# A change to a kernel

A Trainium2 kernel in raw Bass for eight cores. Each change is traced through the code before it is run; then its result is given, and at the end why.

## The inputs

From the reference program:

~~~python
kernel_name = 'mk_macaron_d1_jaxref_1024_28f417'
def setup_inputs(seed: int = 0):
    np.random.seed(seed)
    _w = jnp.asarray
    def _L0_attn_setup():
        import jax, jax.numpy as jnp
        import numpy as np
        D_MODEL = 1024
        NUM_HEADS = 16
        HEAD_DIM = D_MODEL // NUM_HEADS
        MAX_SEQ_LEN = 2048
        def _rope_tables(seq_len, head_dim):
            inv_freq = 1.0 / 10000.0 ** (jnp.arange(0, head_dim, 2, dtype=jnp.float32) / head_dim)
            pos = jnp.arange(seq_len, dtype=jnp.float32)
            freqs = jnp.einsum('i,j->ij', pos, inv_freq)
            return (jnp.cos(freqs), jnp.sin(freqs))
        def _apply_rope(x, cos_half, sin_half):
            x_even = x[..., ::2]
            x_odd = x[..., 1::2]
            rot_even = x_even * cos_half - x_odd * sin_half
            rot_odd = x_even * sin_half + x_odd * cos_half
            return jnp.stack([rot_even, rot_odd], axis=-1).reshape(x.shape)
        key = jax.random.key(seed)
        ks = jax.random.split(key, 9)
        B, S = (2, 2048)
        glorot = lambda k: jax.random.normal(k, (D_MODEL, D_MODEL), dtype=jnp.float32) * (1.0 / np.sqrt(D_MODEL))
        return {'x': jax.random.normal(ks[0], (B, S, D_MODEL), dtype=jnp.float32), 'wq': glorot(ks[1]), 'bq': jnp.zeros((D_MODEL,), jnp.float32), 'wk': glorot(ks[2]), 'bk': jnp.zeros((D_MODEL,), jnp.float32), 'wv': glorot(ks[3]), 'bv': jnp.zeros((D_MODEL,), jnp.float32), 'wo': glorot(ks[4]), 'bo': jnp.zeros((D_MODEL,), jnp.float32)}
    _L0_attn_in = _L0_attn_setup()
    def _L0_ffn_setup():
        import jax, jax.numpy as jnp
        import numpy as np
        NUM_EXPERTS = 8
        EXPERT_CAPACITY = 2.0
        DIM = 1024
        HIDDEN_DIM = 4096
        key = jax.random.key(seed)
        k_x, k_g, k_w1, k_w2 = jax.random.split(key, 4)
        n, t, d, f, e = (8, 1024, DIM, HIDDEN_DIM, NUM_EXPERTS)
        x = jax.random.normal(k_x, (n, t, d), dtype=jnp.float32)
        gate_w = jax.random.normal(k_g, (e, d), dtype=jnp.float32) * 0.02
        w1 = jax.random.normal(k_w1, (e, d, f), dtype=jnp.float32) * 0.02
        w2 = jax.random.normal(k_w2, (e, f, d), dtype=jnp.float32) * 0.02
        return {'x': x, 'gate_w': gate_w, 'w1': w1, 'w2': w2}
    _L0_ffn_in = _L0_ffn_setup()
    _d = {
        "L0_attn_x": _L0_attn_in["x"],
        "L0_attn_wq": _L0_attn_in["wq"],
        "L0_attn_bq": _L0_attn_in["bq"],
        "L0_attn_wk": _L0_attn_in["wk"],
        "L0_attn_bk": _L0_attn_in["bk"],
        "L0_attn_wv": _L0_attn_in["wv"],
        "L0_attn_bv": _L0_attn_in["bv"],
        "L0_attn_wo": _L0_attn_in["wo"],
        "L0_attn_bo": _L0_attn_in["bo"],
        "L0_ffn_gate_w": _L0_ffn_in["gate_w"],
        "L0_ffn_w1": _L0_ffn_in["w1"],
        "L0_ffn_w2": _L0_ffn_in["w2"],
    }
    _x0 = _d["L0_attn_x"]
    _d["L0_attn_x"] = jax.random.normal(jax.random.fold_in(jax.random.key(seed), 1), (8, 4096, 1024), dtype=_x0.dtype)
    del _x0
    return _d
~~~

## The kernel

This version passes the check below. Parts that the changes do not touch are left out, as marked.

~~~python
import numpy as np
from contextlib import ExitStack
from itertools import chain, count
import concourse.bass as bass
import concourse.mybir as mybir
from concourse.bass import IndirectOffsetOnAxis
from concourse.bass_utils import run_bass_kernel_spmd
F32 = mybir.dt.float32
BF16 = mybir.dt.bfloat16
U32 = mybir.dt.uint32
I32 = mybir.dt.int32
ALU = mybir.AluOpType
AF = mybir.ActivationFunctionType
AX = mybir.AxisListType.X
S_LEN, D, H, DH, E, FF = 4096, 1024, 16, 64, 8, 4096
NT = S_LEN // 128
NCORES = 8
CAP = 1024
SEARCH = 15
def host_consts():
    c = {}
    c["ident"] = np.eye(128, dtype=np.float32)
    c["identf"] = np.eye(128, dtype=np.float32)
    k2 = np.arange(128)
    same = k2[:, None] % 8 == k2[None, :] % 8
    c["blk"] = same.astype(np.float32)
    c["tri"] = (same & (k2[:, None] < k2[None, :])).astype(np.float32)
    c["iota128"] = np.broadcast_to(np.arange(128, dtype=np.float32), (128, 128)).copy()
    c["iota8"] = np.broadcast_to(np.arange(8, dtype=np.float32), (128, 8)).copy()
    masks = np.zeros((128, 4 * SEARCH), np.uint32)
    for it in range(SEARCH):
        for j in range(4):
            masks[:, 4 * it + j] = j << (28 - 2 * it)
    c["masks"] = masks
    tokval = np.zeros((128, NT, E, 2), np.float32)
    tokval[..., 0] = np.arange(NT)[None, :, None]
    tokval[..., 1] = np.arange(128)[:, None, None]
# ... lines 38 to 43 stand in the diff
    c["cos_t"] = np.cos(freqs).astype(np.float32)
    c["sin_t"] = np.sin(freqs).astype(np.float32)
    return c
CONST_SPECS = {
    "ident": ([128, 128], F32, BF16), "identf": ([128, 128], F32, F32),
    "blk": ([128, 128], F32, BF16), "tri": ([128, 128], F32, BF16),
# ... lines 50 to 55 stand in the diff
    "_ldx0": 128, "_ldx1": 128, "_ldx2": 128, "_ldx3": 128, "_xst0": 176, "_xst1": 176, "_xst2": 160,
    "_var": 32, "_sd": 32, "_xn": 32, "_trD": 32, "_trE": 32, "_gts": 32,
    "_sx": 1, "_ex": 1, "_pr": 1, "_prT": 1, "_cn": 15, "_ct": 15, "_rt": 1, "_of": 1, "_ps": 1, "_pT": 1,
    "_lA": 16, "_lM": 16, "_ls": 8, "_vals": 1, "_ga0": 128, "_ga1": 128, "_ga2": 128, "_ga3": 128, "_ga4": 128, "_ga5": 128, "_ga6": 128, "_ga7": 128,
    "_xiD": 8, "_xiE": 8, "_xt": 896,
    "_hp": 256, "_gel": 256, "_yp": 128, "_yev": 128,
    "_sca0": 512, "_sca1": 512, "_sca2": 512, "_sca3": 512,
    "_w1l0": 352, "_w1l1": 352, "_w1l2": 336, "_w1l3": 336, "_w1l4": 336, "_w1l5": 336,
    "_w2A": 1024, "_w2B": 1024,
}
ATTN_SEMS = (
    "_wq", "_wk", "_wv", "_wo", "_bl", "_xl0", "_xl1", "_xl2", "_cs0", "_cs1", "_xn", "_axD",
    "_axE0", "_axE1", "_axE2", "_axE3", "_axE4", "_axE5", "_rt", "_vone", "_rp", "_vr", "_xt0", "_xt1", "_qt0", "_qt1", "_kt0", "_kt1", "_ks0", "_ks1", "_vs0", "_vs1", "_kl0", "_kl1", "_vl0", "_vl1",
    "_qk", "_ex", "_pv", "_mk", "_oE", "_rS0", "_rS1", "_rc", "_rd0", "_rd1", "_bc", "_nm",
    "_xr0", "_xr1", "_x2v", "_xs0", "_xs1", "_n2", "_ns0", "_ns1", "_nt0", "_nt1", "_gs", "_st", "_sd", "_rb",
)
NP = 4
def pair_steps(c):
    return 4 * (c + 1)
def first_step(gp):
    c, p = gp // 8, gp % 8
    return 16 * c * (c + 1) + p * pair_steps(c)
def stream(c):
    ca, co = c + 1, c - 1
    if c == 7:
        yield from (("apply", 22, 0), ("stats", 23, 0), ("pause", 0, 0), ("root", 23, 0), ("gate", 22, 0),
                    ("apply", 23, 0), ("pause", 0, 0), ("pause", 0, 0), ("gate", 23, 0))
    if c < 7:
        for j in range(4):
            t = {0: 4 * co - 2, 3: 4 * co}.get(j, -1)
            for part in range(6):
# ... lines 87 to 162 left out
def build_program():
# ... lines 164 to 176 left out
    cdram["tokval"] = nc.dram_tensor("c_tokval", [128, NT * E * 2], F32, kind="ExternalInput").ap()
# ... lines 178 to 181 left out
    kT_d = nc.dram_tensor("kT_d", [8, 128, S_LEN], BF16, kind="Internal").ap()
    v_d = nc.dram_tensor("v_d", [8, 128, NT, 130], BF16, kind="Internal").ap()
# ... lines 184 to 186 left out
    def semaphores(stage, names):
        return {n: es.enter_context(nc.semaphore(stage + n)) for n in names}
    G = semaphores("", ("c_ld", "c_ldg", "wbf"))
    csb = {}
    for k, (sh, dt, sbdt) in CONST_SPECS.items():
        csb[k] = es.enter_context(nc.sbuf_tensor("s_" + k, sh, sbdt))
    csb["gateT"] = es.enter_context(nc.sbuf_tensor("s_gateT", [128, 64], BF16))
    def _(sync):
        for k, (sh, dt, sbdt) in CONST_SPECS.items():
            if sbdt == dt:
                sync.dma_start(out=csb[k][:], in_=cdram[k]).then_inc(G["c_ld"], 16)
    block.sync(_)
    def _(gp):
        for k, (sh, dt, sbdt) in CONST_SPECS.items():
            if sbdt != dt:
                gp.dma_start(out=csb[k][:], in_=cdram[k]).then_inc(G["c_ldg"], 16)
        gp.dma_start(out=csb["gateT"][:].rearrange("p (c e) -> p c e", c=8),
# ... lines 204 to 209 left out
    def emit_ffn(t, run, S, src, target, copy_in, fence, scored):
        ffn = ExitStack()
        sb = lambda name, sh, dt: ffn.enter_context(nc.sbuf_tensor(t + name, sh, dt))
        ps = lambda name, sh, dt: ffn.enter_context(nc.psum_tensor(t + name, sh, dt))
        at = {name: run * per_run for name, per_run in FFN_COUNTS.items()}
        def wait_stage(eng):
            for sem, value in fence:
                eng.wait_ge(sem, value)
# ... lines 218 to 233 left out
        vals4 = vals[:].rearrange("p (i e v) -> p i e v", i=NT, e=E)
# ... lines 235 to 237 left out
        xnb = [sbe(f"_xn{i}", [128, D], BF16) for i in range(3)]
# ... lines 239 to 243 left out
        mx = sbe("_mx", [128, NT], F32)
        sm = sbe("_sm", [128, NT], F32)
# ... lines 246 to 280 left out
        def _(sync):
            wait_stage(sync)
            for i in range(0 if scored else NT):
                if i >= 4:
                    sync.wait_ge(S["_xn"], at["_xn"] + i - 3)
# ... lines 286 to 289 left out
            for k in range(NT if scored else NT - 4, NT):
                sync.wait_ge(S["_xn"], at["_xn"] + k + 1)
# ... lines 292 to 304 left out
        def _(s):
            wait_stage(s)
            s.wait_ge(G["c_ld"], C_LD)
            for i in range(0 if scored else NT + 1):
                if i < NT:
                    s.wait_ge(S["_var"], at["_var"] + i + 1)
                    s.activation(out=sd[i % 2][:], in_=mv[i % 2][:, 1:2], func=AF.Sqrt, bias=csb["eps"][:]).then_inc(S["_sd"], 1)
                if i >= 1:
# ... lines 313 to 316 left out
                    s.copy(out=xnT[k % 2][:], in_=ln_tr[k % 2]).then_inc(S["_trE"], 1)
            s.activation(out=sd[0][:], in_=csb["eps"][:], func=AF.Exp)
            s.wait_ge(S["_sx"], at["_sx"] + 1)
            s.activation(out=prob[:], in_=prob[:], func=AF.Exp).then_inc(S["_ex"], 1)
        block.scalar(_)
        def _(v):
# ... lines 323 to 326 left out
            for i in range(0 if scored else NT + 1):
                if i < NT:
# ... lines 329 to 336 left out
                if i >= 1:
# ... lines 338 to 346 left out
                    v.drain().then_inc(S["_xn"], 1)
            if not scored:
                v.wait_ge(S["_gts"], at["_gts"] + NT)
            sc3 = (scores[:] if scored else score).rearrange("p (i e) -> p i e", e=E)
# ... lines 351 to 353 left out
            v.tensor_tensor(out=pr3, in0=sc3, in1=mx[:].unsqueeze(2).to_broadcast([128, NT, E]), op=ALU.subtract)
            v.drain().then_inc(S["_sx"], 1)
            v.wait_ge(S["_ex"], at["_ex"] + 1)
# ... lines 357 to 360 left out
            v.tensor_tensor(out=pr3, in0=pr3, in1=mx[:].unsqueeze(2).to_broadcast([128, NT, E]), op=ALU.mult)
# ... lines 362 to 364 left out
            v.tensor_copy(cand[:], csb["masks"][:, 0:4])
            for it in range(SEARCH):
# ... lines 367 to 371 left out
                step = csb["masks"][:, 4 * (it + 1):4 * (it + 2)] if it + 1 < SEARCH else csb["masks"][:, 0:1].to_broadcast([128, 4])
# ... lines 373 to 433 left out
        def _(tn):
# ... lines 435 to 437 left out
            for i in range(0 if scored else NT + 1):
                if i < NT:
                    tn.wait_ge(S["_xn"], at["_xn"] + i + 1)
                    if i >= 2:
                        tn.wait_ge(S["_trE"], at["_trE"] + i - 1)
                    for dc in range(8):
                        inst = tn.transpose(ln_tr[i % 2][:, dc * 128:(dc + 1) * 128], xnb[i % 3][:, dc * 128:(dc + 1) * 128], csb["ident"][:])
                    inst.then_inc(S["_trD"], 1)
                if i >= 1:
                    k = i - 1
                    tn.wait_ge(S["_trE"], at["_trE"] + k + 1)
                    for dc in range(8):
                        inst = tn.matmul(score[:, k * 8:(k + 1) * 8], xnT[k % 2][:, dc * 128:(dc + 1) * 128],
                                         csb["gateT"][:, dc * 8:(dc + 1) * 8], start=(dc == 0), stop=(dc == 7))
                    inst.then_inc(S["_gts"], 1)
            tn.wait_ge(S["_pr"], at["_pr"] + 1)
            for hi in range(2):
                inst = tn.transpose(tr_ps.ap()[:, hi * 128:(hi + 1) * 128], prob[:, hi * 128:(hi + 1) * 128], csb["identf"][:])
            inst.then_inc(S["_prT"], 1)
            for it in range(SEARCH):
                tn.wait_ge(S["_cn"], at["_cn"] + it + 1)
                tn.matmul(count, csb["blk"][:], cnt[:], start=True, stop=True).then_inc(S["_ct"], 1)
            tn.wait_ge(S["_rt"], at["_rt"] + 1)
            tn.matmul(offset[:, 0:4], csb["tri"][:], tot[:], start=True, stop=True)
            tn.matmul(offset[:, 4:8], csb["blk"][:], tot[:], start=True, stop=True).then_inc(S["_of"], 1)
            tn.wait_ge(S["_ps"], at["_ps"] + 1)
            for hi in range(2):
                inst = tn.transpose(tr_ps.ap()[:, hi * 128:(hi + 1) * 128], sgt[:, hi * 128:(hi + 1) * 128], csb["identf"][:])
            inst.then_inc(S["_pT"], 1)
        block.tensor(_)
        def _(gp):
            def load_w1(n):
                gp.dma_start(out=w1sb[n % 6][:], in_=w1[n]).then_inc(S[f"_w1l{n % 6}"], 16)
            def load_w2(half, e, k):
                gp.dma_start(out=w2sb[half][:, k * 2048:(k + 1) * 2048], in_=w2[16 * e + 8 * half + k]).then_inc(S["_w2A" if half == 0 else "_w2B"], 16)
            def gather(e):
                gp.wait_ge(S["_ls"], at["_ls"] + e + 1)
                if e == 1:
                    gp.wait_ge(S["_xiD"], at["_xiD"] + 8)
                elif e >= 2:
                    gp.wait_ge(S["_xt"], at["_xt"] + 128 * (e - 1))
                for j in range(8):
                    gp.indirect_dma_start(out=xin_st[:, j * D:(j + 1) * D], out_offset=None, in_=xn_sp,
                                          in_offset=IndirectOffsetOnAxis(ap=idx[e % 2][:, j:j + 1], axis=0)).then_inc(S[f"_ga{j}"], 16)
            def scatter(e, half, j):
                n = 16 * e + 8 * half + j
                gp.wait_ge(S["_yev"], at["_yev"] + n + 1)
                if half == 0 and j == 0:
                    if e >= 1:
                        for s4 in range(4):
                            gp.wait_ge(S[f"_sca{s4}"], at[f"_sca{s4}"] + 64 * e)
                    elif copy_in:
                        gp.wait_ge(S["_ini"], at["_ini"] + 128)
# ... lines 491 to 500 stand in the diff
            g1 = gp1[:].rearrange("p (i e) -> p i e", e=E)
            g2 = gp2[:].rearrange("p (i e) -> p i e", e=E)
            gp.tensor_scalar(out=gp1[:], in0=prob[:], scalar1=0.5, scalar2=None, op0=ALU.mult)
            gp.drain()
            gp.tensor_copy(vals4[:, :, :, 2], g1)
            gp.drain()
            gp.tensor_tensor(out=g2, in0=g1, in1=vals4[:, :, :, 2], op=ALU.subtract)
            gp.drain()
            gp.tensor_copy(vals4[:, :, :, 3], g2)
            gp.drain()
            gp.tensor_tensor(out=g1, in0=g2, in1=vals4[:, :, :, 3], op=ALU.subtract)
# ... lines 512 to 517 stand in the diff
            for e in range(E):
                for m in range(10):
                    gp.wait_ge(S["_hp"], at["_hp"] + 32 * e + 2 * m + 2)
                    load_w1(16 * e + m + 6)
                    if e == 0:
                        load_w2(m // 8, 0, m % 8)
                    elif m % 2 == 1:
                        load_w2(1, e, m // 2)
                    if copy_in and 1 <= e <= 4 and m % 2 == 0 and m < 8:
                        gp.dma_start(out=wbf[e - 1][:, m * 1024:(m + 2) * 1024],
                                     in_=wqkvo[("wq", "wk", "wv", "wo")[e - 1]][:, m * 1024:(m + 2) * 1024]).then_inc(G["wbf"], 16)
                    if m == 9 and e + 1 < E:
                        gather(e + 1)
                if e >= 1:
                    load_w2(1, e, 5)
                for half in range(2):
                    for j in range(8):
                        scatter(e, half, j)
                        if half == 0 and e == 0 and j < 6:
                            load_w2(1, 0, 2 + j)
                        elif half == 0 and e >= 1 and j < 2:
                            load_w2(1, e, 6 + j)
                        if half == 0 and j >= 2 and e + 1 < E:
                            load_w1(16 * (e + 1) + j - 2)
                        elif half == 1 and e + 1 < E:
                            load_w2(0, e + 1, j)
        block.gpsimd(_)
        def _(tn):
            def list_half(e, hf):
                tn.wait_ge(S["_lA"], at["_lA"] + 2 * e + hf + 1)
                hot = hotA0 if (e, hf) == (0, 1) else hotA
                for i16 in range(16):
                    i = 16 * hf + i16
                    inst = tn.matmul(listed, hot[:, i16 * 128:(i16 + 1) * 128], hotB[:, i * 40:(i + 1) * 40], start=(i == 0), stop=(i == NT - 1))
                inst.then_inc(S["_lM"], 1)
            def turn(j):
                for dc in range(8):
                    inst = tn.transpose(xi_tr[j % 2][:, dc * 128:(dc + 1) * 128], xin_st[:, j * D + dc * 128:j * D + (dc + 1) * 128], csb["ident"][:])
# ... lines 556 to 594 left out
        def _(s):
            def untangle(j):
                s.wait_ge(S["_xiD"], at["_xiD"] + j + 1)
                s.copy(out=xinT[:].rearrange("p (c t) -> p c t", c=8)[:, :, j * 128:(j + 1) * 128],
# ... lines 599 to 606 left out
        def _(v):
            def make_list(e):
# ... lines 609 to 611 left out
                v.tensor_tensor(out=hot8[:].rearrange("p (i j) -> p i j", j=8), in0=je.to_broadcast([128, NT, 8]),
                                in1=csb["iota8"][:].unsqueeze(1).to_broadcast([128, NT, 8]), op=ALU.is_equal)
# ... lines 614 to 616 left out
                v.tensor_tensor(out=hotB[:].rearrange("p (i v j) -> p i v j", v=5, j=8),
                                in0=hot8[:].rearrange("p (i j) -> p i j", j=8).unsqueeze(2).to_broadcast([128, NT, 5, 8]),
                                in1=vals4[:, :, e, :].unsqueeze(3).to_broadcast([128, NT, 5, 8]), op=ALU.mult)
                for hf in range(2):
# ... lines 621 to 623 left out
                    v.tensor_tensor(out=hot[:].rearrange("p (i q) -> p i q", q=128),
                                    in0=pe[:, 16 * hf:16 * hf + 16, :].to_broadcast([128, 16, 128]),
                                    in1=csb["iota128"][:].unsqueeze(1).to_broadcast([128, 16, 128]), op=ALU.is_equal)
# ... lines 627 to 657 left out
    def emit_attn(t, fence, weights_free):
        att = ExitStack()
        sb = lambda name, sh, dt: att.enter_context(nc.sbuf_tensor(t + name, sh, dt))
        ps = lambda name, sh, dt: att.enter_context(nc.psum_tensor(t + name, sh, dt))
        S = semaphores(t, ATTN_SEMS)
        def wait_stage(eng):
            for sem, value in fence:
                eng.wait_ge(sem, value)
        w_sb = {m: sb("_" + m, [128, 8 * D], BF16) for m in ("wq", "wk", "wv", "wo")}
        brow = sb("_brow", [4, D], BF16)
        kbuf = [sb(f"_kb{i}", [128, S_LEN], BF16) for i in range(2)]
        vbuf = [sb(f"_vb{i}", [128, NT * 130], BF16) for i in range(2)]
        QT = [sb(f"_QT{i}", [128, 8 * 512], BF16) for i in range(2)]
        OT = [sb(f"_OT{i}", [128, 8 * 512], BF16) for i in range(2)]
        kst = [sb(f"_kst{i}", [128, D], BF16) for i in range(2)]
        vst = [sb(f"_vst{i}", [128, 8 * 130], BF16) for i in range(2)]
        xb = [sb(f"_xb{i}", [128, D], F32) for i in range(3)]
        xnb = [sb(f"_xn{i}", [128, D], BF16) for i in range(2)]
        xnT = [sb(f"_xnT{i}", [128, D], BF16) for i in range(2)]
        cosb = [sb(f"_cos{i}", [128, 2 * 32], F32) for i in range(2)]
        sinb = [sb(f"_sin{i}", [128, 2 * 32], F32) for i in range(2)]
        nsin = sb("_nsin", [128, 32], F32)
        x2t = [sb(f"_x2t{i}", [128, D], F32) for i in range(2)]
        t1 = [sb("_t1", [128, 512], F32)[:], x2t[0][:, 0:512]]
        t2 = [sb("_t2", [128, 512], F32)[:], x2t[0][:, 512:1024]]
        qkb = [[sb(f"_rot{m}{i}", [128, D], BF16) for i in range(2)] for m in "qk"]
        P = [sb(f"_P{i}", [128, 1024], BF16) for i in range(NP)]
        oU = [sb(f"_oU{i}", [65, 512], F32) for i in range(4)]
        bc = sb("_bcr", [64, 1024], F32)
        R = [sb(f"_R{i}", [128, 8], F32) for i in range(2)]
        Rr = [sb(f"_Rr{i}", [128, 8], F32) for i in range(2)]
        xn2 = sb("_xn2", [128, D], BF16)
        xnT2 = sb("_xnT2", [128, D], BF16)
        bst = sb("_bst", [128, 12], F32)
        mv = sb("_mv", [128, 2], F32)
# ... lines 693 to 698 stand in the diff
        x2_turned = [(f"_nt{i % 2}", 16 * (i // 2 + 1)) for i in range(30)] + [("_xt0", 272), ("_xt1", 272)]
        xn2s = [xn2] * 28 + [xnb[0], xnb[1], qkb[0][0], qkb[0][1]]
        xnT2s = [xnT2] * 28 + [xnT[0], xnT[1], kst[0], kst[1]]
        s_ps = [ps(f"_s{i}", [128, 1024], F32) for i in range(2)]
        o_ps = [ps(f"_o{i}", [128, 512], F32) for i in range(2)]
        ax_ps = [ps(f"_ax{i}", [128, 512], F32) for i in range(2)]
        banks = [ax_ps[0].ap(), ax_ps[1].ap()] + [s_ps[i // 2].ap()[:, i % 2 * 512:i % 2 * 512 + 512] for i in range(4)]
        def axf(u):
# ... lines 707 to 712 stand in the diff
                eng.wait_ge(S["_pv"], first_step(gp - 1))
            if p == 0:
                for par in range(2):
# ... lines 716 to 722 stand in the diff
            sync.wait_ge(G["wbf"], 256)
            for r, m in enumerate(("wq", "wk", "wv", "wo")):
                sync.dma_start(out=w_sb[m][:], in_=wbf[r]).then_inc(S["_" + m], 16)
            wait_stage(sync)
            def load_x(i):
                if i < NT:
                    if i >= 3:
                        sync.wait_ge(S["_xn"], i - 2)
                    sync.dma_start(out=xb[i % 3][:], in_=x_res[i * 128:(i + 1) * 128, :]).then_inc(S[f"_xl{i % 3}"], 16)
            def load_angles(k):
                if k < 16:
                    if k >= 2:
                        sync.wait_ge(S["_rp"], 8 * (k - 1))
                    for tab, name in ((cosb, "cos_t"), (sinb, "sin_t")):
                        sync.dma_start(out=tab[k % 2][:].rearrange("p (i c) -> p i c", i=2),
                                       in_=cdram[name][k * 256:(k + 1) * 256, :].rearrange("(i p) c -> p i c", p=128)).then_inc(S[f"_cs{k % 2}"], 16)
            def store_v(i):
                sync.wait_ge(S["_vr"], 2 * (i + 1))
                sync.dma_start(out=v_d[:, :, i, :].rearrange("c p v -> p c v"),
                               in_=vst[i % 2][:].rearrange("p (c v) -> p c v", c=8)).then_inc(S[f"_vs{i % 2}"], 16)
            def turn_x(i):
                if i < NT:
                    sync.wait_ge(S["_xn"], i + 1)
                    if i >= 2:
                        sync.wait_ge(S["_axD"], units_through(i - 2))
                    sync.dma_start_transpose(out=xnT[i % 2][:].rearrange("p (c s) -> p c s", c=8), in_=xnb[i % 2][:]).then_inc(S[f"_xt{i % 2}"], 16)
            def turn_q(i):
                ca, j = i // 4, i % 4
                sync.wait_ge(S["_rp"], 4 * i + 2)
                if ca >= 2:
                    sync.wait_ge(S["_qk"], first_step(8 * (ca - 1)))
                sync.dma_start_transpose(out=QT[ca % 2][:].rearrange("p (c s) -> p c s", c=8)[:, :, j * 128:(j + 1) * 128],
# ... lines 755 to 767 stand in the diff
                elif i in (28, 29, 30):
                    sync.wait_ge(S["_xn"], NT)
                else:
                    before = i - 2 if i < 28 else 26
                    sync.wait_ge(S["_n2"], before + 1)
                    sync.wait_ge(S[f"_xs{before % 2}"], 16 * (before // 2 + 1))
                sync.dma_start(out=x2s[i][:], in_=x_res[i * 128:(i + 1) * 128, :]).then_inc(S[x1_loaded[i][0]], 16)
            def store_x2(i):
                sync.wait_ge(S["_x2v"], 2 * (i + 1))
                sync.dma_start(out=out[i * 128:(i + 1) * 128, :], in_=x2s[i][:]).then_inc(S[f"_xs{i % 2}"], 16)
            def turn_x2(i):
                sync.wait_ge(S["_n2"], i + 1)
                if i < 28:
                    sync.wait_ge(S["_gs"], i)
                elif i < 30:
                    sync.wait_ge(S["_axD"], units_through(NT - 1))
                else:
                    sync.wait_ge(S[f"_ks{i % 2}"], 256)
                sync.dma_start_transpose(out=xnT2s[i][:].rearrange("p (c s) -> p c s", c=8), in_=xn2s[i][:]).then_inc(S[x2_turned[i][0]], 16)
                sync.dma_start(out=xn_sp[i * 128:(i + 1) * 128, :], in_=xn2s[i][:]).then_inc(S[f"_ns{i % 2}"], 16)
            def fill(c):
                if c == 7:
                    for i in (28, 29, 30):
                        load_x1(i)
                for kind, i, part in stream(c):
                    if kind == "proj":
                        if part == 0:
                            load_x(i + 3)
                            turn_x(i + 1)
                            if i % 4 >= 1:
# ... lines 798 to 828 left out
            def sums_out(gp):
                b = gp % 2
                for h in range(2):
                    sync.wait_ge(S["_oE"], 2 * gp + h + 1)
                    sync.dma_start(out=R[b][:, 4 * h:4 * h + 4], in_=oU[2 * b + h][64:65, :]).then_inc(S[f"_rS{b}"], 16)
# ... lines 834 to 876 left out
        def _(gp_):
# ... lines 878 to 881 left out
            def fill(c):
                for kind, i, part in stream(c):
# ... lines 884 to 886 left out
                    if m < 2:
# ... lines 888 to 891 left out
                        gp_.tensor_tensor(out=qkb[m][i % 2][:, half * 512:(half + 1) * 512], in0=t1[r % 2], in1=t2[r % 2],
                                          op=ALU.add).then_inc(S["_rp"], 1)
                    yield
            def mask(g, k):
                gp_.wait_ge(S["_ex"], g + 1)
# ... lines 897 to 900 left out
                pass
            pieces, done = chain.from_iterable(fill(c) for c in range(8) if sums_on_gpsimd(c)), 0
            for c in range(8):
                for p in range(8):
                    for k in range(pair_steps(c)):
                        g = first_step(8 * c + p) + k
                        if 1 <= k <= 4:
                            mask(g - 1, k - 1)
                        due = fill_due(c, p * pair_steps(c) + k)
                        for done in range(done + 1, due + 1):
                            next(pieces, None)
                        if k == 3 and c == 0:
                            mask(g, 3)
        block.gpsimd(_)
        def _(s):
            wait_stage(s)
            units = count()
            def fill(c):
                for kind, i, part in stream(c):
                    if kind in ("proj", "out"):
                        for _p in range(8):
                            yield
                        u = next(units)
                        if kind == "proj" and part >= 4:
                            s.wait_ge(S["_axD"], u + 1)
                            if i >= 2:
                                s.wait_ge(S[f"_vs{i % 2}"], 16 * (i // 2))
                            s.copy(out=vst[i % 2][:].rearrange("p (h f) -> p h f", f=65)[:, 8 * (part - 4):8 * (part - 4) + 8, 0:64],
                                   in_=axf(u).rearrange("p (h f) -> p h f", f=64)).then_inc(bank_free(u), 1)
                            s.drain().then_inc(S["_vr"], 1)
                        yield
# ... lines 932 to 937 stand in the diff
            pieces, done = chain.from_iterable(fill(c) for c in range(8) if copies_on_scalar(c)), 0
            for c in range(8):
                for p in range(8):
                    gp = 8 * c + p
                    for k in range(pair_steps(c)):
                        g = first_step(gp) + k
                        q0 = 128 * k if k < 4 else 0
                        s.wait_ge(S["_qk"], g + 1)
                        if g >= NP:
# ... lines 947 to 953 stand in the diff
                        for done in range(done + 1, due + 1):
                            next(pieces, None)
            s.wait_ge(S["_rp"], 4 * NT)
            s.activation(out=late[:, 20:21], in_=csb["eps"][:], func=AF.Sqrt)
            for k in range(5):
                if k < 4:
                    s.wait_ge(S["_st"], k + 1)
                    s.activation(out=late[:, 8 + k:9 + k], in_=late[:, 2 * k + 1:2 * k + 2], func=AF.Sqrt, bias=csb["eps"][:]).then_inc(S["_sd"], 1)
                if k >= 1:
                    i = 27 + k
                    s.wait_ge(S["_rb"], k)
                    s.wait_ge(S[f"_{'xq'[i // 30]}t{i % 2}"], 256)
                    s.activation(out=xn2s[i][:], in_=x2s[i][:], func=AF.Identity, scale=late[:, 11 + k:12 + k],
                                 bias=late[:, 15 + k:16 + k]).then_inc(S["_n2"], 1)
            s.activation(out=late[:, 21:22], in_=csb["eps"][:], func=AF.Exp)
        block.scalar(_)
        def _(tn):
            wait_stage(tn)
            units = count()
            def project(i, m, half):
                u = next(units)
                if UNIT_TURN[u] > 0:
                    tn.wait_ge(bank_free(u), UNIT_TURN[u])
                if i == 0 and half == 0:
                    tn.wait_ge(S["_" + m], 16)
                    tn.wait_ge(S["_bl"], 64)
                for dc in range(8):
                    tn.matmul(axf(u), xnT[i % 2][:, dc * 128:(dc + 1) * 128],
                              w_sb[m][:, dc * D + half * 512:dc * D + half * 512 + 512], start=(dc == 0), stop=False)
                    yield
                r = ("wq", "wk", "wv").index(m)
                tn.matmul(axf(u), csb["sel4"][:, r * 128:(r + 1) * 128], brow[:, half * 512:(half + 1) * 512],
                          start=False, stop=True).then_inc(S["_axD"], 1)
                yield
            def out_project(co, j, half):
# ... lines 989 to 992 left out
                for p in range(8):
                    tn.wait_ge(S["_nm"], 8 * co + p + 1)
                    tn.matmul(axf(u), OT[co % 2][:, p * 512 + j * 128:p * 512 + (j + 1) * 128],
                              w_sb["wo"][:, p * D + half * 512:p * D + half * 512 + 512], start=(p == 0), stop=False)
                    yield
                tn.matmul(axf(u), csb["sel4"][:, 3 * 128:4 * 128], brow[:, half * 512:(half + 1) * 512],
                          start=False, stop=True).then_inc(S["_axD"], 1)
                yield
            def gate(i):
                u = next(units)
                tn.wait_ge(bank_free(u), UNIT_TURN[u])
                tn.wait_ge(S[x2_turned[i][0]], x2_turned[i][1])
                for dc in range(8):
                    inst = tn.matmul(axf(u)[:, 0:8], xnT2s[i][:, dc * 128:(dc + 1) * 128], csb["gateT"][:, dc * 8:(dc + 1) * 8],
                                     start=(dc == 0), stop=(dc == 7))
                inst.then_inc(S["_axD"], 1)
                yield
            def fill(c):
                for kind, i, part in stream(c):
                    if kind == "proj":
                        if part == 0:
                            tn.wait_ge(S[f"_xt{i % 2}"], 16 * (i // 2 + 1))
                        yield from project(i, ("wq", "wk", "wv")[part // 2], part % 2)
                    elif kind == "out":
                        yield from out_project(i // 4, i % 4, part)
                    elif kind == "gate":
                        yield from gate(i)
                    elif kind == "pause":
                        yield
            def score(gp, k):
                c, p = gp // 8, gp % 8
# ... lines 1024 to 1031 stand in the diff
                if g >= 2:
                    tn.wait_ge(S["_ex"], g - 1)
                else:
                    for b in (2 * g + 2, 2 * g + 3):
# ... lines 1036 to 1042 stand in the diff
                c = gp // 8
                g = first_step(gp) + k
                kb = 4 * c + k if k < 4 else k - 4
                q0 = 128 * k if k < 4 else 0
                if k == 0:
                    tn.wait_ge(S[f"_vl{gp % 2}"], 16 * (gp // 2 + 1))
                if k < 4:
                    tn.wait_ge(S["_mk"], 4 * gp + k + 1)
                else:
                    tn.wait_ge(S["_ex"], g + 1)
                for h in range(2):
                    if k == 0 and gp >= 1:
                        tn.wait_ge(S["_oE"], 2 * gp - 1 + h)
                    inst = tn.matmul(o_ps[h].ap()[0:65, q0:512], vbuf[gp % 2][:, kb * 130 + 65 * h:kb * 130 + 65 * h + 65],
                                     P[g % NP][:, h * 512 + q0:(h + 1) * 512], start=(k == 0), stop=(k == pair_steps(c) - 1))
                inst.then_inc(S["_pv"], 1)
            for _x in fill(-1):
                pass
            pieces, done = chain.from_iterable(fill(c) for c in range(8)), 0
            for done in range(1, AHEAD_FIRST + 1):
                next(pieces)
            for c in range(8):
                for p in range(8):
                    gp = 8 * c + p
                    for k in range(pair_steps(c)):
                        score(gp, k)
                        if k > 3:
                            weigh(gp, k - 2)
                        elif k == 3:
                            weigh(gp, 0)
                        elif k < 2 and gp >= 1:
# ... lines 1074 to 1086 left out
        def _(v):
            wait_stage(v)
            units = count()
            def ln_stats(i):
                if i < NT:
# ... lines 1092 to 1111 left out
            def ln_root(i):
                if i < NT:
                    root(mv, nw)
            def ln_apply(i):
                if i < NT:
                    if i >= 2:
                        v.wait_ge(S[f"_xt{i % 2}"], 16 * (i // 2))
                    v.tensor_scalar(out=xnb[i % 2][:], in0=xb[i % 3][:], scalar1=mv[:, 0:1], scalar2=nw[:, 2:3],
                                    op0=ALU.subtract, op1=ALU.mult).then_inc(S["_xn"], 1)
            def rotate(c, u, i, m, half):
# ... lines 1122 to 1144 left out
                if not sums_on_gpsimd(c):
                    if half == 0:
                        v.wait_ge(S[f"_{'qk'[m]}t{i % 2}"], 16 * (i // 2))
                    v.tensor_tensor(out=qkb[m][i % 2][:, half * 512:(half + 1) * 512], in0=t1[n], in1=t2[n],
# ... lines 1149 to 1222 left out
                        yield
                    elif kind == "pause":
                        yield
            def take(gp):
                v.wait_ge(S["_pv"], first_step(gp) + pair_steps(gp // 8))
                for h in range(2):
                    v.tensor_copy(oU[2 * (gp % 2) + h][:], o_ps[h].ap()[0:65, :]).then_inc(S["_oE"], 1)
            def invert(gp):
                v.wait_ge(S[f"_rS{gp % 2}"], 32 * (gp // 2 + 1))
                v.reciprocal(out=Rr[gp % 2][:], in_=R[gp % 2][:]).then_inc(S["_rc"], 1)
            def share(gp):
                c, p = gp // 8, gp % 8
                v.wait_ge(S["_bc"], 16 * (gp + 1))
                v.drain()
                for h in range(2):
                    inst = v.tensor_tensor(out=OT[c % 2][64 * h:64 * h + 64, p * 512:(p + 1) * 512], in0=oU[2 * (gp % 2) + h][0:64, :],
                                           in1=bc[:, h * 512:(h + 1) * 512], op=ALU.mult)
                inst.then_inc(S["_nm"], 1)
            for i in range(2):
                v.memset(vst[i][:], 1.0)
            v.drain().then_inc(S["_vone"], 1)
            for i in range(2):
                ln_stats(i)
                ln_root(i)
                ln_apply(i)
                v.drain()
            for _x in fill(-1):
                pass
            pieces, done = chain.from_iterable(fill(c) for c in range(8)), 0
            for c in range(8):
# ... lines 1253 to 1259 stand in the diff
                            next(pieces, None)
                        if k == pair_steps(c) - 1:
                            if gp >= 2:
                                share(gp - 2)
                                v.drain()
                            if gp >= 1:
                                invert(gp - 1)
            for _x in pieces:
                pass
            take(63)
            share(62)
            root(mv2, nw2)
            invert(63)
            ln2_apply(27)
            share(63)
            for _x in fill(8):
                pass
        block.vector(_)
        att.close()
        return [(S["_xs0"], 256), (S["_xs1"], 256), (S["_ns0"], 256), (S["_ns1"], 256), (S["_gs"], NT)]
    ffn_sems = semaphores("f", FFN_COUNTS)
    done1 = emit_ffn("a", 0, ffn_sems, x_in, x_res, True, [], False)
    done2 = emit_attn("c", done1, (ffn_sems["_yp"], 16 * E - 8))
    done3 = emit_ffn("b", 1, ffn_sems, out, out, False, done2, True)
    def _(sync):
        for sem, value in done3:
            sync.wait_ge(sem, value)
    block.sync(_)
    es.close()
    return nc
def make_in_maps(L0_attn_x, L0_attn_wq, L0_attn_bq, L0_attn_wk, L0_attn_bk,
# ... lines 1291 to 1293 left out
    perm = np.concatenate([h * DH + np.r_[np.arange(0, DH, 2), np.arange(1, DH, 2)]
                           for h in range(H)])
    def by_row(w):
        return np.ascontiguousarray(w.reshape(8, 128, D).transpose(1, 0, 2)).reshape(128, 8 * D)
    shared = {
        "wq": by_row(L0_attn_wq[:, perm]), "wk": by_row(L0_attn_wk[:, perm]),
        "wv": by_row(L0_attn_wv), "wo": by_row(L0_attn_wo),
        "bq": np.ascontiguousarray(L0_attn_bq[perm]).reshape(1, D),
        "bk": np.ascontiguousarray(L0_attn_bk[perm]).reshape(1, D),
        "bv": np.ascontiguousarray(L0_attn_bv).reshape(1, D),
        "bo": np.ascontiguousarray(L0_attn_bo).reshape(1, D),
        "gate_wT": np.ascontiguousarray(L0_ffn_gate_w.T),
        "w1": np.ascontiguousarray(L0_ffn_w1.reshape(E, 8, 128, 16, 2, 128).transpose(0, 3, 2, 4, 1, 5)).reshape(E * 16, 128, 2048),
        "w2": np.ascontiguousarray(L0_ffn_w2.reshape(E, 8, 4, 128, 2, 512).transpose(0, 4, 1, 3, 2, 5)).reshape(E * 16, 128, 2048),
# ... lines 1308 to 1311 left out
    for b in range(L0_attn_x.shape[0]):
        m = dict(shared)
        m["x"] = np.ascontiguousarray(L0_attn_x[b])
        in_maps.append(m)
    return in_maps
def kernel(**inputs):
# ... lines 1318 to 1320 left out
    return np.stack([res.results[b]["out"] for b in range(NCORES)], axis=0)
~~~

## The check

Each version is built for the chip and then run in the instruction-level simulator with its race detector on. The run must end, and the outputs must be finite and agree with the reference within bounds. A version can fail by a data race, a semaphore race, a deadlock, NaN or inf, wrong values, a read of memory that it has not written, or a refusal by the build. The simulator fills memory that was never written with NaN and refuses most reads of bytes that still belong to an earlier tile.

## Change 1, to the kernel above

~~~diff
--- before.py
+++ after.py
@@ -38,6 +38,7 @@
     c["tokval"] = tokval.reshape(128, NT * E * 2)
     c["sel4"] = np.repeat(np.eye(4, dtype=np.float32), 128, axis=1)
     c["eps"] = np.full((128, 1), 1e-5, np.float32)
+    c["minus20"] = np.full((128, 1), -20.0, np.float32)
     inv_freq = (1.0 / 10000.0 ** (np.arange(0, DH, 2, dtype=np.float32) / DH)).astype(np.float32)
     pos = np.arange(S_LEN, dtype=np.float32)
     freqs = (pos[:, None] * inv_freq[None, :]).astype(np.float32)
@@ -50,6 +51,7 @@
     "iota128": ([128, 128], F32, BF16), "iota8": ([128, 8], F32, BF16),
     "masks": ([128, 4 * SEARCH], U32, U32),
     "sel4": ([4, 512], F32, BF16), "eps": ([128, 1], F32, F32),
+    "minus20": ([128, 1], F32, F32),
 }
 FFN_COUNTS = {
     "_ini": 128, "_tv": 16,
@@ -491,10 +493,6 @@
                 gp.indirect_dma_start(out=target.rearrange("s (h c) -> (s h) c", h=2),
                                       out_offset=IndirectOffsetOnAxis(ap=idx2[e % 2][:, 2 * j + half:2 * j + half + 1], axis=0),
                                       in_=ysb[n % 4][:], in_offset=None, compute_op=ALU.add).then_inc(S[f"_sca{n % 4}"], 16)
-            if not scored:
-                gp.wait_ge(S["_xn"], at["_xn"] + NT)
-            for n in range(6):
-                load_w1(n)
             gp.wait_ge(S["_tv"], at["_tv"] + 16)
             gp.tensor_copy(vals4[:, :, :, 0:2], tvs[:].rearrange("p (i e v) -> p i e v", i=NT, e=E))
             gp.wait_ge(S["_pr"], at["_pr"] + 1)
@@ -512,6 +510,8 @@
             gp.drain()
             gp.tensor_copy(vals4[:, :, :, 4], g1)
             gp.drain().then_inc(S["_vals"], 1)
+            for n in range(6):
+                load_w1(n)
             for k3 in range(0 if scored else 3):
                 gp.wait_ge(S[f"_xst{k3}"], at[f"_xst{k3}"] + FFN_COUNTS[f"_xst{k3}"])
             gather(0)
@@ -693,6 +693,7 @@
         nw = sb("_nw", [128, 5], F32)
         mv2 = sb("_mv2", [128, 2], F32)
         nw2 = sb("_nw2", [128, 5], F32)
+        k0 = OT[1]
         x2s = [x2t[i % 2] for i in range(28)] + [xb[0], xb[1], xb[2], x2t[0]]
         x1_loaded = [(f"_xr{i % 2}", 16 * (i // 2 + 1)) for i in range(28)] + [("_xl0", 192), ("_xl1", 192), ("_xl2", 176), ("_xr0", 240)]
         late = t1[0]
@@ -707,6 +708,10 @@
             return banks[UNIT_BANK[u]]
         def bank_free(u):
             return S[f"_axE{UNIT_BANK[u]}"]
+        def turned_k(i):
+            if i < 4:
+                return k0[:].rearrange("p (c s) -> p c s", c=8)[:, :, i * 128:(i + 1) * 128]
+            return kst[i % 2][:].rearrange("p (c s) -> p c s", c=8)
         def load_kv(eng, gp):
             c, p, b = gp // 8, gp % 8, gp % 2
             if gp >= 2:
@@ -716,7 +721,8 @@
                     eng.wait_ge(S[f"_ks{par}"], 32 * (c + 1))
                     eng.wait_ge(S[f"_vs{par}"], 32 * (c + 1))
             keys = 512 * (c + 1)
-            eng.dma_start(out=kbuf[b][:, 0:keys], in_=kT_d[p][:, 0:keys]).then_inc(S[f"_kl{b}"], 16)
+            if c >= 1:
+                eng.dma_start(out=kbuf[b][:, 0:keys], in_=kT_d[p][:, 0:keys]).then_inc(S[f"_kl{b}"], 16)
             eng.dma_start(out=vbuf[b][:, 0:4 * (c + 1) * 130], in_=v_d[p][:, 0:4 * (c + 1), :].rearrange("p t v -> p (t v)")).then_inc(S[f"_vl{b}"], 16)
         def _(sync):
             sync.wait_ge(*weights_free)
@@ -755,13 +761,13 @@
                                          in_=qkb[0][i % 2][:]).then_inc(S[f"_qt{i % 2}"], 16)
             def turn_k(i):
                 sync.wait_ge(S["_rp"], 4 * i + 4)
-                if i >= 2:
+                if i >= 6:
                     sync.wait_ge(S[f"_ks{i % 2}"], 16 * (i // 2))
-                sync.dma_start_transpose(out=kst[i % 2][:].rearrange("p (c s) -> p c s", c=8), in_=qkb[1][i % 2][:]).then_inc(S[f"_kt{i % 2}"], 16)
+                sync.dma_start_transpose(out=turned_k(i), in_=qkb[1][i % 2][:]).then_inc(S[f"_kt{i % 2}"], 16)
             def store_k(i):
                 sync.wait_ge(S[f"_kt{i % 2}"], 16 * (i // 2 + 1))
                 sync.dma_start(out=kT_d[:, :, i * 128:(i + 1) * 128].rearrange("c p s -> p c s"),
-                               in_=kst[i % 2][:].rearrange("p (c s) -> p c s", c=8)).then_inc(S[f"_ks{i % 2}"], 16)
+                               in_=turned_k(i)).then_inc(S[f"_ks{i % 2}"], 16)
             def load_x1(i):
                 if i < 2:
                     sync.wait_ge(S["_rp"], 32)
@@ -932,6 +938,12 @@
                     elif kind == "gate":
                         next(units)
                         yield
+            def take(gp):
+                s.wait_ge(S["_pv"], first_step(gp + 1))
+                if gp >= 2:
+                    s.wait_ge(S["_nm"], gp - 1)
+                for h in range(2):
+                    s.copy(out=oU[2 * (gp % 2) + h][:], in_=o_ps[h].ap()[0:65, :]).then_inc(S["_oE"], 1)
             s.wait_ge(S["_vone"], 1)
             for _x in fill(-1):
                 pass
@@ -947,7 +959,9 @@
                             s.wait_ge(S["_pv"], g - NP + 1)
                         s.activation(out=P[g % NP][:].rearrange("p (h q) -> p h q", h=2)[:, :, q0:512],
                                      in_=s_ps[g % 2].ap().rearrange("p (h q) -> p h q", h=2)[:, :, q0:512],
-                                     func=AF.Exp, scale=0.125).then_inc(S["_ex"], 1)
+                                     func=AF.Exp, scale=0.125, bias=csb["minus20"][:]).then_inc(S["_ex"], 1)
+                        if k == 1 and 1 <= gp <= 48:
+                            take(gp - 1)
                         if k == 2 and p < 7 and c < 7:
                             load_kv(s, gp + 1)
                         due = fill_due(c, p * pair_steps(c) + k)
@@ -1024,8 +1038,13 @@
                 g = first_step(gp) + k
                 kb = 4 * c + k if k < 4 else k - 4
                 q0 = 128 * k if k < 4 else 0
+                keys = kbuf[gp % 2][:, kb * 128:(kb + 1) * 128] if c >= 1 else k0[:, p * 512 + kb * 128:p * 512 + (kb + 1) * 128]
+                if gp == 0 and k == 0:
+                    for par in range(2):
+                        tn.wait_ge(S[f"_kt{par}"], 32)
                 if k == 0:
-                    tn.wait_ge(S[f"_kl{gp % 2}"], 16 * (gp // 2 + 1))
+                    if c >= 1:
+                        tn.wait_ge(S[f"_kl{gp % 2}"], 16 * (gp // 2 - 3))
                     if p == 0:
                         for par in range(2):
                             tn.wait_ge(S[f"_qt{par}"], 32 * (c + 1))
@@ -1036,7 +1055,7 @@
                         tn.wait_ge(S[f"_axE{b}"], 4)
                 for h in range(2):
                     inst = tn.matmul(s_ps[g % 2].ap()[:, h * 512 + q0:(h + 1) * 512],
-                                     kbuf[gp % 2][64 * h:64 * h + 64, kb * 128:(kb + 1) * 128],
+                                     keys[64 * h:64 * h + 64, :],
                                      QT[c % 2][64 * h:64 * h + 64, p * 512 + q0:(p + 1) * 512], start=True, stop=True)
                 inst.then_inc(S["_qk"], 1)
             def weigh(gp, k):
@@ -1253,7 +1272,7 @@
                 for p in range(8):
                     gp = 8 * c + p
                     for k in range(pair_steps(c)):
-                        if k == 1 and gp >= 1:
+                        if k == 1 and gp >= 49:
                             take(gp - 1)
                         due = fill_due(c, p * pair_steps(c) + k)
                         for done in range(done + 1, due + 1):
~~~

### Trace

1. The hunks, in order.
 - `host_consts` and `CONST_SPECS` gain `minus20`, [128,1] F32, loaded on `c_ld`.
 - FFN gpsimd: the `_xn` wait and the six `load_w1` calls leave their place. The loads return after `_vals`, without the wait.
 - Attention: `k0 = OT[1]`. `turned_k(i)` gives k0 for i < 4 and `kst` otherwise.
 - `load_kv` skips the K load at c = 0, so `_kl` gets no increments for gp 0..7.
 - `turn_k` waits on `_ks` only from i = 6. `turn_k` and `store_k` use `turned_k(i)`.
 - Scalar gets `take` for pairs 0..47 (`o_ps` to `oU`, `_oE`). The Exp gains a bias of -20.
 - `score` reads k0 at c = 0, waits `_kt` at gp 0, and waits `_kl` only for c >= 1, at 16*(gp//2 - 3).
 - Vector `take` stays for 48..63.

2. `minus20`. Source and SBUF dtypes match, so the sync loop loads it. The FFN scalar body waits `C_LD` before attention starts. The definition of `C_LD`, the DRAM declaration and the host map are in left-out lines. Space: the printed attention tensors add up as w 65536, brow 2048, kbuf 16384, vbuf 16640, QT and OT 32768, kst 4096, vst 4160, xb 12288, xnb and xnT 8192, angles 1152, x2t 8192, t1 and t2 4096, qkb 8192, P 8192, oU 8192, bc 4096, R and Rr 128, xn2 and xnT2 4096, small ones 104. That is 208552. Constants with gateT are 2944 plus 4 new, giving 211500 against about 212,800. It fits there; the FFN total cannot be formed.

3. Bias value. LayerNormed inputs and weights of scale 1/32 make q and k about unit variance, so 0.125*s is about unit. exp(s-20) is near 2e-9, with small values near e^-26. BF16 and FP32 hold both. The ones column of V carries the same factor, so the division cancels it. The [128,1] bias is a legal pointer operand. No underflow or inf follows.

4. Moved w1 loads. The removed wait was `_xn` at NT. The loads now follow `gp.wait_ge(S["_pr"], ...)`. Unscored, vector reaches `_sx` only after `_gts` at NT, which needs every `_xn`, and `_pr` comes after `_ex`. So the order is implied, and is stronger. The copy into `vals4` does lose the `_xn` wait, but `vals` is named before the early `xnb` buffers, and the scored run already made that copy with no `_xn` wait. It also waits `_tv`. Nothing wrong shows.

5. k0 layout. `turned_k(i)` writes column c*512 + i*128. `score` reads p*512 + kb*128 with kb = k in 0..3. These agree, and the partitions 64h..64h+63 match QT. Could turn_k(4) help `_kt0` reach 32 early? The old `turn_k(4)` waited `_ks0` at 32, so store_k(2), with its wait `_kt0` at 32, must precede it on sync. That closes it. The first `kst` uses are now i = 4, 5; i = 6 waits `_ks0` at 48, meaning stores 0, 2, 4. Good.

6. Is k0 overwritten by share(8) while still read? share(8) needs `_bc`, which needs `_oE` of pair 8, then `_pv`, then score(8), which waits `_kl0` at 16. load_kv(8) first waited `_ks` at 64. Stores 0..3 and the scores of c = 0 are done by then. `_kl`: gp 8 waits 16, gp 9 waits 16, gp 10 waits 32, gp 63 waits 448 after 28 loads. Correct.

7. Scalar `take`. At gp = 1, k = 1 it waits `_pv` 4; at gp = 48 it waits 672 for take(47). The PV of the previous pair's last step comes after score(gp,1), which does not need a later Exp, and weigh(gp,0) is issued at k = 3. `_nm >= gp-1` covers share(gp-2), so it covers oU readers and also invert(gp-2), which read R[b]. Do both engines' `_oE` increments mix? Vector take(48) needs pv of pair 48, whose first weigh waited `_oE` 96, all of scalar's increments. Ordered. `o_ps` banks: the next pair's first write waits `_oE`, so no bank conflict.

8. The removed `_kl` wait at c = 0 and what hung on it. Pair 0's load is not issued on scalar: its printed body goes from `fill(-1)` straight to `pieces`, and its only call is `load_kv(s, gp + 1)`. The p == 0 waits `_vs{par}` at 32*(c+1) belong to load_kv(0), on the other engine that loads. Scalar's load_kv(1), at gp 0, k = 2, has p = 1 and gp < 2, so it waits on nothing. It reads `v_d[1][:, 0:4, :]`, tiles 0..3. What orders it after store_v(2) and store_v(3)?

9. Before the change: scalar waited `_qk` 3. score(0,0) waited `_kl0` 16, incremented by load_kv(0), which was issued only after `_vs0` and `_vs1` reached 32. That chain gave the order.

10. After it: score(0,0) waits `_kt` 32, `_qt` 32 and `_axE` 4. Those say that transposes landed and PSUM banks were copied out, nothing about `store_v(3)`. `_vl0` is waited only in weigh(0,0), called at k == 3, after score(0,2). Scalar's own fill waits `_vs0` 16 for i = 2 and `_vs1` 16 for i = 3, thus only stores 0 and 1. Its next such waits, `_vs0` 32 at i = 4 and `_vs1` 32 at i = 5, lie in fill(0). Tile 4's part 4 comes after 36 earlier pieces plus 8 yields, tile 5's after 90 plus 8. The 24 units give 216 pieces over 32 steps, about 7 a step, so about 14 are done before step 2's load, unless `AHEAD_FIRST`, unseen, adds to them. `fill_due` itself is left out.

11. Could queue order help? The stores are on sync, the load on scalar. The Trainium skill's DMA page says DMAs are not ordered even on one engine, and only the full completion semaphore shows that data landed. A side path through tensor's fill (xt1 at 48 for tile 5) lies 54 pieces in, past step 2 unless `AHEAD_FIRST`, unseen, is large. load_kv(2) waits `_pv` 4, behind `_vl0`, so it is ordered again. The gap is load_kv(1) alone.

12. Weighing. The K path, the scalar take and the bias hold. The DRAM read of `v_d[1]` tile 3 is left with no edge from its store; timing may often give right data, but a race detector that follows semaphores should report it. The remaining doubt is in left-out lines of the fill schedule. The forecast is a data race on `v_d`.

Verdict before the run: it fails with a data race (chance of passing: 14 in 100).

### Result

The version failed with a data race.

~~~text
RaceCondition: Single-core race (core 0)
READ(v_d) without proper synchronization with prior op WRITE(v_d) that updates c_vs1 to 32, but this READ only waited on c_vs1 >= 16. Both are SDMA packets (numbered per (queue, engine) ring, over the whole run, in the order their producers registered them): prior is packets on HWDGE queue of SP (qSPDynamicHW) engines 0,1,2,3,4,5,6,7,8,9,10,11,12,13,14,15 (#168 on engine 0); current is packets on HWDGE queue of Activation (qActDynamicHW) engines 0,1,2,3,4,5,6,7,8,9,10,11,12,13,14,15 (#0 on engine 0): different DMA queues, and nothing but a waited semaphore orders packets across queues. Remedy: [cut]
Prior Instruction I-12958 :  SP DMACopy out=[dt.bfloat16@v_d_set+390:[[4160, 128], [532480, 8], [1, 130]]] in=[dt.bfloat16@c_vst1_set:[[1040, 128], [130, 8], [1, 130]]] queue=qSPDynamicHW mode=Copy oob_is_err=True cce_op=AluOpType.bypass single_packet=False ant_dge_precooked=True  update:S[c_vs1]+=16
Current Instruction I-14914 : ACT DMACopy out=[dt.bfloat16@c_vb1_set:[[4160, 128], [1, 520]]] in=[dt.bfloat16@v_d_set+532480:[[4160, 128], [1, 520]]] queue=qActDynamicHW mode=Copy oob_is_err=True cce_op=AluOpType.bypass single_packet=False ant_dge_precooked=True  update:S[c_vl1]+=16
~~~

## Trying a fix

Steps 8 to 10 of the trace found this: I-14914 is `load_kv(s, 1)` reading `v_d[1]` tiles 0 to 3, and I-12958 is `store_v(3)`, which brings `_vs1` to 32. The patch waits on `_vs0`, for tile 2, as well. The waits must stand before that load.

~~~diff
--- before.py
+++ after.py
@@ -721,4 +721,7 @@
                     eng.wait_ge(S[f"_ks{par}"], 32 * (c + 1))
                     eng.wait_ge(S[f"_vs{par}"], 32 * (c + 1))
+            if gp == 1:
+                for par in range(2):
+                    eng.wait_ge(S[f"_vs{par}"], 32)
             keys = 512 * (c + 1)
             if c >= 1:
~~~

Both full counts now precede the read, so tiles 0 to 3 have landed. Before the change, scalar was held behind the same stores even earlier, so no new deadlock is expected. Later `_vs` increments follow these: the copy of tile 4 or 5 waits 32 first. No space is added. From c = 1 `_kl` still supplies the order. A fault later in attention or in the second FFN may remain hidden, mostly in left-out schedule lines. Chance of passing: 82 in 100.

The patched version passed the check.

The run confirms that the two `_vs` waits at gp == 1 close the race, with no deadlock in the simulator; the patched version was not run on a chip. The patch cures the fault and keeps every part of the change. Scalar gives up running ahead at gp 0, k = 2, until the stores of tiles 2 and 3 have landed. The same waits could stand in scalar's body before `load_kv(s, gp + 1)`.

## Why change 1 failed

The rule that decides the case, in the message and on the Trainium skill's DMA page, is that only a waited completion semaphore orders DMAs across queues. Before the change, pair 0's K load, issued behind the store waits, released `score(0, 0)`, and scalar waited `_qk` before it loaded. On a chip the load may fetch bytes of `v_d` before the store lands. Whether timing hides this is not run.

The trace in hindsight. The forecast was right, and by the real cause. Steps 8 to 10 decided it, and the passing run of the patched version agrees.

Step 2 is false in "Constants with gateT are 2944 plus 4 new, giving 211500": the old constants with `gateT` add to 2948 bytes, so the totals of what is printed are 2952 and 211504, still under about 212,800.

Step 4's aliasing, and the stream and `fill_due` pacing in steps 10 and 11, rested on left-out lines. The failing run settles the doubt over `AHEAD_FIRST` and the fill schedule for tile 3: neither ordered this load. The message names tile 3 only. No run tested the wait for tile 2's store alone.

To carry over. When a change drops a load together with the wait on its semaphore, list what that wait ordered indirectly, including other engines' DMAs that read DRAM scratch with no wait of their own.
